# A change to a kernel

A Trainium2 kernel in Tile for eight cores. Each change is traced through the code before it is run; then its result is given, and at the end why.

## The inputs

From the reference program:

~~~python
kernel_name = 'mk_audio_tower_d1_tok_audfeat1024_r4_675259'
~~~

The reference program's inputs, by name, type and shape, before any split over the cores:

~~~text
x: bfloat16 [8, 750, 256]
L0_tok_W: bfloat16 [256, 768]
L0_tok_b: bfloat16 [256]
L0_attn_Wk: bfloat16 [256, 256]
L0_attn_Wq: bfloat16 [256, 256]
L0_attn_Wv: bfloat16 [256, 256]
L0_attn_Wp: bfloat16 [256, 256]
L0_attn_bp: bfloat16 [256]
L0_ffn_w1: bfloat16 [4, 256, 1024]
L0_ffn_b1: bfloat16 [4, 1024]
L0_ffn_w2: bfloat16 [4, 1024, 256]
L0_ffn_b2: bfloat16 [4, 256]
L0_ffn_wr: bfloat16 [256, 4]
L0_ffn_br: bfloat16 [4]
~~~

## The kernel

This version passes the check below.

~~~python
import numpy as np
import ml_dtypes
import concourse.bass as bass
import concourse.tile as tile
from concourse import mybir
from concourse.libnrt import PhysicalAddress, get_dma_mask_from_physical, logical_to_physical_core_id
BF = mybir.dt.bfloat16
F32 = mybir.dt.float32
ACT = mybir.ActivationFunctionType
ALU = mybir.AluOpType
AX = mybir.AxisListType
ENG = mybir.EngineType
T = 744
TS = [128, 128, 128, 128, 128, 104]
Q0 = [0, 384]
QN = [384, 360]
EXP_SET = "natural_log_exp_and_others"
GELU_SET = "gelu_and_others"
def input_shard_spec():
    return {"x": (("core_a", "core_b", "hbm"), None, None)}
def _consts():
    ident = np.eye(128, dtype=np.float32)
    mix = np.zeros((3, 128, 128), np.float32)
    onesp = np.zeros((3, 128, 128), np.float32)
    for k in range(3):
        for a in range(4):
            for b in range(4):
                if a != b:
                    mix[k, 32 * a, 32 * b + k] = 1.0
        for b in range(4):
            onesp[k, 0:4, 32 * b + k] = 1.0
    row0 = np.zeros((128, 128), np.float32)
    row0[0, :] = 1.0
    return np.concatenate([ident, row0, *mix, *onesp], axis=1).astype(ml_dtypes.bfloat16)
def _cf():
    p = np.arange(128)
    even = ((p % 32) < 16).astype(np.float32)
    tri = np.zeros((4, 4), np.float32)
    for e in range(4):
        for j in range(e):
            tri[e, j] = 1.0
    eps = np.full((128, 1), 1e-5, np.float32)
    hm = (p[:, None] // 16 == np.arange(8)[None, :]).astype(np.float32)
    return np.concatenate(
        [even[:, None], 1 - even[:, None], np.tile(tri.reshape(1, 16), (128, 1)), eps, hm], axis=1
    ).astype(np.float32)
def kernel(tc, ins, outs):
    nc = tc.nc
    out = outs[0]
    x = ins["x"]
    V, S, G, PE = nc.vector, nc.scalar, nc.gpsimd, nc.tensor
    cdram = nc.inline_tensor(_consts(), name="kconst_bf")
    cfdram = nc.inline_tensor(_cf(), name="kconst_f")
    with (
        tc.sbuf_pool(name="per", bufs=1) as per,
        tc.sbuf_pool(name="work", bufs=2) as work,
        tc.sbuf_pool(name="slow", bufs=1) as slow,
        tc.psum_pool(name="psS", bufs=2) as psS,
        tc.psum_pool(name="psO", bufs=1) as psO,
        tc.psum_pool(name="psM", bufs=1) as psM,
        tc.psum_pool(name="psF", bufs=2) as psF,
    ):
        cb = per.tile([128, 8, 128], BF, name="cb")
        cf = per.tile([128, 27], F32, name="cf")
        xs = per.tile([128, 6, 256], BF, name="xs")
        tw = per.tile([128, 2, 768], BF, name="tw")
        aw = per.tile([128, 4, 2, 256], BF, name="aw")
        w1 = [per.tile([128, 2, 1024], BF, name=f"w1_{e}") for e in range(4)]
        w2 = [per.tile([128, 8, 256], BF, name=f"w2_{e}") for e in range(4)]
        b1r = per.tile([32, 128], BF, name="b1r")
        b2r = per.tile([4, 256], BF, name="b2r")
        wr = per.tile([128, 2, 4], BF, name="wr")
        bb = per.tile([128, 2, 256], BF, name="bb")
        bbc = per.tile([128, 256], BF, name="bbc")
        bpb = per.tile([128, 256], BF, name="bpb")
        brb = per.tile([128, 4], BF, name="brb")
        xT = [per.tile([128, 2, 512], BF, name="xTa"), per.tile([128, 2, 384], BF, name="xTb")]
        twT = per.tile([128, 6, 256], BF, name="twT")
        awT = [per.tile([128, 2, 256], BF, name=f"awT{i}") for i in range(4)]
        h = [per.tile([128, 256], F32, name=f"h{i}") for i in range(6)]
        h2 = [per.tile([128, 256], F32, name=f"hr{i}") for i in range(6)]
        lgs = [per.tile([128, 3, 4], F32, name=f"lgs{i}") for i in range(2)]
        sels = [per.tile([128, 3, 4], F32, name=f"sels{i}") for i in range(2)]
        anchor = [per.tile([128, 1], F32, name=f"anc{i}") for i in range(2)]
        hn = [per.tile([128, 3, 256], BF, name=f"hn{i}") for i in range(2)]
        hnT = [per.tile([128, 2, 384], BF, name=f"hnT{i}") for i in range(2)]
        qT = [per.tile([128, 2, 384], BF, name=f"qT{i}") for i in range(2)]
        kM = [per.tile([128, 2, 8, 384], BF, name=f"kM{i}") for i in range(2)]
        v1 = [per.tile([128, 3, 16, 17], BF, name=f"v1_{i}") for i in range(2)]
        b1c = per.tile([128, 32], F32, name="b1c")
        gpad = per.tile([128, 32], BF, name="gpad")
        cg = per.tile([128, 256], BF, name="cg")
        dmat = per.tile([128, 3, 256], BF, name="dmat")
        y = [per.tile([128, 3, 256], BF, name=f"y{i}") for i in range(2)]
        yT = [per.tile([128, 2, 384], BF, name=f"yT{i}") for i in range(2)]
        xnT = [per.tile([128, 2, 384], BF, name=f"xnT{i}") for i in range(2)]
        gt = [per.tile([128, 3, 4], F32, name=f"gt{i}") for i in range(2)]
        gp = [per.tile([128, 4, 32], BF, name=f"gp{i}") for i in range(2)]
        ot = [per.tile([128, 3, 256], BF, name=f"ot{i}") for i in range(2)]
        hT = [[per.tile([128, 8, 384], BF, name=f"hT{e}")] for e in range(4)]
        rcs = [per.tile([128, 2, 3, 8, 1], F32, name=f"rc{i}") for i in range(2)]
        flag = [per.tile([1, 1], mybir.dt.int32, name=f"flag{i}") for i in range(2)]
        Pt = [per.tile([128, 2, 384], BF, name=f"P{i}") for i in range(8)]
        pcount = [0]
        every = per.tile([128, 7, 6, 256], BF, name="every")
        warm = per.tile([128, 512], BF, name="warm")
        V.memset(warm[:], 0.0)
        nc.sync.dma_start(xs[:, 0:2, :], x[0, 0:256, :].rearrange("(t p) d -> p t d", p=128))
        nc.scalar.dma_start(cb[:, 0:2, :], cdram[:, 0:256].rearrange("p (k c) -> p k c", c=128))
        nc.sync.dma_start(xs[:, 2:4, :], x[0, 256:512, :].rearrange("(t p) d -> p t d", p=128))
        nc.scalar.dma_start(tw[:], ins["L0_tok_W"][:, :].rearrange("(c p) d -> p c d", p=128))
        nc.scalar.dma_start(b1r[:], ins["L0_ffn_b1"][:, :].rearrange("e (m p) -> (e m) p", p=128))
        for i, n in ((0, "Wq"), (1, "Wk"), (2, "Wv"), (3, "Wp")):
            nc.sync.dma_start(aw[:, i, :, :], ins["L0_attn_" + n][:, :].rearrange("(c p) d -> p c d", p=128))
        V.memset(bb[:], 0.0)
        G.dma_start(cf[:], cfdram[:, :])
        nc.sync.dma_start(bb[0:1, 0, :], ins["L0_tok_b"][:].unsqueeze(0))
        nc.sync.dma_start(xs[:, 4, :], x[0, 512:640, :])
        nc.sync.dma_start(xs[0:110, 5, :], x[0, 640:750, :])
        nc.sync.dma_start(bb[0:1, 1, :], ins["L0_attn_bp"][:].unsqueeze(0))
        nc.sync.dma_start(bbc[:], ins["L0_tok_b"][:].unsqueeze(0).broadcast_to([128, 256]))
        nc.sync.dma_start(wr[:], ins["L0_ffn_wr"][:, :].rearrange("(c p) e -> p c e", p=128))
        nc.sync.dma_start(brb[:], ins["L0_ffn_br"][:].unsqueeze(0).broadcast_to([128, 4]))
        for e in range(4):
            nc.sync.dma_start(w1[e][:], ins["L0_ffn_w1"][e, :, :].rearrange("(c p) h -> p c h", p=128))
        nc.sync.dma_start(bpb[:], ins["L0_attn_bp"][:].unsqueeze(0).broadcast_to([128, 256]))
        nc.sync.dma_start(b2r[:], ins["L0_ffn_b2"][:, :])
        nc.sync.dma_start(cb[:, 2:8, :], cdram[:, 256:1024].rearrange("p (k c) -> p k c", c=128))
        for e in range(4):
            nc.sync.dma_start(w2[e][:], ins["L0_ffn_w2"][e, :, :].rearrange("(m p) d -> p m d", p=128))
        ident = cb[:, 0, :]
        row0 = cb[:, 1, :]
        onesc = per.tile([128, 1], BF, name="onesc")
        V.memset(onesc[:], 1.0)
        V.memset(v1[0][:, :, :, 16:17], 1.0)
        V.memset(v1[1][:, :, :, 16:17], 1.0)
        for P in Pt:
            G.memset(P[:, :, 232:384], 0.0)
        G.memset(gp[0][:], 0.0)
        G.memset(gp[1][:], 0.0)
        G.memset(ot[1][:, 2, :], 0.0)
        V.memset(rcs[0][:], 1.0)
        V.memset(rcs[1][:], 1.0)
        nhalf = per.tile([128, 3], F32, name="nhalf")
        V.memset(nhalf[:], -0.5)
        man = tc.manual_schedule(engines={ENG.Activation})
        man.__enter__()
        S.preload_act_table_set(GELU_SET)
        def big(dt=F32, n=512):
            return psS.tile([128, 2, n], dt, name="S", tag="S")
        def misc(shape, dt=F32):
            return psM.tile(shape, dt, name="m", tag="m")
        def fbank(shape, dt=F32):
            return psF.tile(shape, dt, name="f", tag="f")
        def obank(shape, dt=F32):
            return psO.tile(shape, dt, name="po", tag="po")
        def xpose_x(g):
            tl = range(0, 4) if g == 0 else range(4, 6)
            if g == 0:
                for c in range(2):
                    p = fbank([128, 512], BF)
                    for k, i in enumerate(tl):
                        PE.transpose(p[:, k * 128:k * 128 + 128], xs[:, i, c * 128:(c + 1) * 128], ident)
                    (V.tensor_copy if c == 0 else S.copy)(xT[0][:, c, :], p[:])
                V.tensor_copy(xT[1][:, :, 0:128], xT[0][:, :, 384:512])
                return
            p = misc([128, 2, 256], BF)
            for c in range(2):
                for k, i in enumerate(tl):
                    n = 128 if i < 5 else 110
                    PE.transpose(p[:, c, k * 128:k * 128 + n], xs[0:n, i, c * 128:(c + 1) * 128], ident[0:n, 0:n])
            V.tensor_copy(xT[1][:, :, 128:366], p[:, :, 0:238])
        def xpose_tw():
            for o in range(2):
                p = misc([128, 768], BF) if o == 0 else obank([128, 768], BF)
                for k in range(6):
                    PE.transpose(p[:, k * 128:(k + 1) * 128], tw[:, o, k * 128:(k + 1) * 128], ident)
                pv = p[:].rearrange("p (k o) -> p k o", k=6)
                if o == 0:
                    V.tensor_copy(twT[:, :, 0:128], pv)
                else:
                    S.copy(twT[:, 0:3, 128:256], pv[:, 0:3, :])
                    S.copy(twT[:, 3:6, 128:256], pv[:, 3:6, :])
        def xpose_aw(w, dve):
            p = big(BF, 1024)
            for m in range(2):
                for o in range(2):
                    for c in range(2):
                        PE.transpose(p[:, m, (c * 2 + o) * 128:(c * 2 + o + 1) * 128], aw[:, w + m, o, c * 128:(c + 1) * 128], ident)
            for m in range(2):
                (V.tensor_copy if dve else S.copy)(awT[w + m][:].rearrange("p c q -> p (c q)"), p[:, m, 0:512])
        lnw = {}
        def conv_tile(hf, k):
            if k == 0:
                lnw[hf] = (work.tile([128, 3, 6], F32, name="st"), work.tile([128, 3, 2], F32, name="mv"))
                if hf == 1:
                    V.memset(lnw[hf][1][:], 1.0)
            st, mv = lnw[hf]
            n = TS[3 * hf + k]
            hk = h[3 * hf + k]
            if (hf, k) in ((0, 2), (1, 0)):
                p = big()[:, 0, 0:256]
            else:
                p = fbank([128, 256])
            pk = p[0:n, :]
            if hf == 0:
                PE.matmul(pk, row0[:, 0:n], bb[:, 0, :], start=True, stop=False)
            for j in range(3):
                for c in range(2):
                    t0 = k * 128 + 3 * j
                    PE.matmul(pk, xT[hf][:, c, t0:t0 + n], twT[:, j * 2 + c, :], start=(hf == 1 and j == 0 and c == 0), stop=(j == 2 and c == 1))
            if hf == 0:
                V.bn_stats(st[0:n, k, :], pk)
                V.bn_aggr(mv[0:n, k, :], st[0:n, k, :])
                if k == 2:
                    ln1_rs(0)
                S.copy(hk[0:n, :], pk)
            else:
                V.tensor_tensor(hk[0:n, :], pk, bbc[0:n, :], op=ALU.add)
                V.bn_stats(st[0:n, k, :], hk[0:n, :])
                V.bn_aggr(mv[0:n, k, :], st[0:n, k, :])
        def ln1_rs(hf):
            mv = lnw[hf][1]
            rs = work.tile([128, 3], F32, name="rs")
            S.activation(rs[:], mv[:, :, 1], ACT.Ln, bias=cf[:, 18:19])
            S.activation(rs[:], rs[:], ACT.Exp, scale=-0.5)
            lnw[hf] = lnw[hf] + (rs,)
        def ln1(hf):
            if hf == 1:
                ln1_rs(hf)
            st, mv, rs = lnw[hf]
            for k in range(3):
                n = TS[3 * hf + k]
                V.tensor_scalar(hn[hf][0:n, k, :], h[3 * hf + k][0:n, :], mv[0:n, k, 0:1], rs[0:n, k:k + 1], op0=ALU.subtract, op1=ALU.mult)
        def xpose(dst, src, hf, psum):
            for c in range(2):
                for k in range(3):
                    n = TS[3 * hf + k]
                    PE.transpose(psum[:, c, k * 128:k * 128 + n], src[0:n, k, c * 128:(c + 1) * 128], ident[0:n, 0:n])
            V.tensor_copy(dst[:, :, 0:QN[hf]], psum[:, :, 0:QN[hf]])
        def qk(hf, hg):
            n = QN[hf]
            for w in (1, 0):
                p = fbank([128, 384])
                for c in range(2):
                    PE.matmul(p[:, 0:n], awT[w][:, c, hg * 128:(hg + 1) * 128], hnT[hf][:, c, 0:n], start=(c == 0), stop=(c == 1))
                if w == 0:
                    if hf == 0 and hg == 0:
                        S.copy(qT[hf][:, hg, 0:n], p[:, 0:n])
                    else:
                        V.tensor_copy(qT[hf][:, hg, 0:n], p[:, 0:n])
                else:
                    kk = work.tile([128, 384], BF, name="kk")
                    V.tensor_copy(kk[:, 0:n], p[:, 0:n])
                    for hl in range(8):
                        V.tensor_scalar(kM[hf][:, hg, hl, 0:n], kk[:, 0:n], cf[:, 19 + hl:20 + hl], None, op0=ALU.mult)
        def vproj(hf):
            for k in range(3):
                n = TS[3 * hf + k]
                p = fbank([128, 256])
                for c in range(2):
                    PE.matmul(p[0:n, :], hnT[hf][:, c, k * 128:k * 128 + n], awT[2][:, c, :], start=(c == 0), stop=(c == 1))
                V.tensor_copy(v1[hf][0:n, k, :, 0:16], p[0:n, :].rearrange("p (h d) -> p h d", h=16))
        UNITS = [
            [[(0, 0, 384)], [(1, 128, 256), (2, 256, 128)]],
            [[(0, 0, 360)], [(1, 0, 360)], [(2, 0, 360)], [(3, 0, 360)], [(4, 128, 232), (5, 256, 104)]],
        ]
        po_t = {}
        po_new = set()
        def unit_qk(hf, hg, pr, u):
            st = big()
            for a in range(2):
                off = 0
                for (kt, qo, n) in UNITS[hf][u]:
                    kn = TS[kt]
                    PE.matmul(
                        st[0:kn, a, off:off + n],
                        kM[kt // 3][:, hg, 2 * pr + a, (kt % 3) * 128:(kt % 3) * 128 + kn],
                        qT[hf][:, hg, qo:qo + n],
                        start=True, stop=True, skip_group_check=True,
                    )
                    off += n
            return st
        def unit_exp(hf, u, st, P):
            off = 0
            for (kt, qo, n) in UNITS[hf][u]:
                kn = TS[kt]
                S.activation(P[0:kn, :, off:off + n], st[0:kn, :, off:off + n], ACT.Exp, scale=0.25)
                if kt >= 3 * hf:
                    G.affine_select(
                        P[0:kn, :, off:off + kn], P[0:kn, :, off:off + kn],
                        pattern=[[0, 2], [1, kn]], compare_op=ALU.is_ge, fill=0.0, base=0, channel_multiplier=-1,
                    )
                off += n
        def av(hf, hg, pr, u, P):
            if (hf, hg) not in po_t:
                po_t[hf, hg] = psO.tile([128, 3, 136], F32, name="po", tag="po")
                po_new.add((hf, hg))
            po = po_t[hf, hg]
            for a in range(2):
                hl = 2 * pr + a
                off = 0
                for (kt, qo, nn) in UNITS[hf][u]:
                    kn = TS[kt]
                    for qt in range(qo // 128, 3):
                        g = hf * 3 + qt
                        c0 = off + qt * 128 - qo
                        PE.matmul(
                            po[:, qt, hl * 17:hl * 17 + 17],
                            P[0:kn, a, c0:c0 + 128],
                            v1[kt // 3][0:kn, kt % 3, hg * 8 + hl, :],
                            start=(hf, hg) in po_new, stop=(kt == g), skip_group_check=True,
                        )
                        po_new.discard((hf, hg))
                    off += nn
        def norm(hf, hg):
            po = po_t[hf, hg]
            pv = po[:].rearrange("p t (h d) -> p t h d", d=17)
            rc = rcs[hf][:, hg]
            for (a, b, n) in ([(0, 3, 128)] if hf == 0 else [(0, 2, 128), (2, 3, 104)]):
                V.reciprocal(rc[0:n, a:b], pv[0:n, a:b, :, 16:17])
                V.tensor_tensor(
                    y[hf][0:n, a:b, hg * 128:(hg + 1) * 128].rearrange("p t (h d) -> p t h d", d=16),
                    pv[0:n, a:b, :, 0:16], rc[0:n, a:b].broadcast_to([n, b - a, 8, 16]), op=ALU.mult)
        def check(hf):
            r = rcs[hf][:].rearrange("p a b c d -> p (a b c d)")
            mm = work.tile([128, 2], F32, name="mm")
            ok = work.tile([128, 2], F32, name="ok")
            bad = work.tile([128, 1], BF, name="bad")
            V.tensor_reduce(mm[:, 0:1], r, axis=AX.X, op=ALU.max)
            V.tensor_reduce(mm[:, 1:2], r, axis=AX.X, op=ALU.min)
            V.tensor_scalar(ok[:, 0:1], mm[:, 0:1], 1e20, None, op0=ALU.is_le)
            V.tensor_scalar(ok[:, 1:2], mm[:, 1:2], 1e-30, ok[:, 0:1], op0=ALU.is_ge, op1=ALU.mult)
            V.tensor_scalar(bad[:], ok[:, 1:2], -1.0, 1.0, op0=ALU.mult, op1=ALU.add)
            pf = misc([1, 1])
            PE.matmul(pf[:], bad[:], onesc[:], start=True, stop=True)
            V.tensor_copy(flag[hf][:], pf[:])
        def safe_attention(hf):
            wk = [min(384, T - 384 * b) for b in range(hf + 1)]
            with tc.For_i(0, 8, 1) as hl:
                for hg in range(2):
                    for qt in range(3):
                        g = 3 * hf + qt
                        n = TS[g]
                        st = big()
                        for b in range(hf + 1):
                            w = min(wk[b], 128 * (g + 1) - 384 * b)
                            PE.matmul(st[0:n, b, 0:w], qT[hf][:, hg, qt * 128:qt * 128 + n],
                                      kM[b][:, hg, bass.ds(hl, 1), 0:w].rearrange("p h t -> p (h t)"), start=True, stop=True)
                        nk = min(T, 128 * (g + 1))
                        sc = slow.tile([128, 768], F32, name="sc")
                        for b in range(hf + 1):
                            w = min(wk[b], nk - 384 * b)
                            V.tensor_copy(sc[0:n, 384 * b:384 * b + w], st[0:n, b, 0:w])
                        G.affine_select(sc[0:n, 128 * g:128 * g + n], sc[0:n, 128 * g:128 * g + n], pattern=[[-1, n]],
                                        compare_op=ALU.is_ge, fill=-3e38, base=0, channel_multiplier=1)
                        mx = work.tile([128, 1], F32, name="mx")
                        V.tensor_reduce(mx[0:n], sc[0:n, 0:nk], axis=AX.X, op=ALU.max)
                        V.tensor_scalar(sc[0:n, 0:nk], sc[0:n, 0:nk], mx[0:n], None, op0=ALU.subtract)
                        pq = slow.tile([128, 768], BF, name="pq")
                        S.activation(pq[0:n, 0:nk], sc[0:n, 0:nk], ACT.Exp, scale=0.25)
                        pt = psS.tile([128, 8, 128], BF, name="S", tag="S")
                        for kt in range(g + 1):
                            kn = TS[kt]
                            PE.transpose(pt[0:kn, kt, 0:n], pq[0:n, 128 * kt:128 * kt + kn], ident[0:n, 0:n])
                        ptb = slow.tile([128, 6, 128], BF, name="ptb")
                        if g == 5:
                            V.tensor_copy(ptb[:, 0:5, 0:n], pt[:, 0:5, 0:n])
                            V.tensor_copy(ptb[0:104, 5, 0:n], pt[0:104, 5, 0:n])
                        else:
                            V.tensor_copy(ptb[:, 0:g + 1, 0:n], pt[:, 0:g + 1, 0:n])
                        po = misc([128, 17])
                        for kt in range(g + 1):
                            kn = TS[kt]
                            PE.matmul(po[0:n, :], ptb[0:kn, kt, 0:n], v1[kt // 3][0:kn, kt % 3, bass.ds(hl + 8 * hg, 1), :].rearrange("p h d -> p (h d)"), start=(kt == 0), stop=(kt == g))
                        rq = work.tile([128, 1], F32, name="rq")
                        V.reciprocal(rq[0:n], po[0:n, 16:17])
                        V.tensor_scalar(y[hf][0:n, qt, bass.ds(hl * 16 + 128 * hg, 16)], po[0:n, 0:16], rq[0:n], None, op0=ALU.mult)
        def guard(hf):
            nonlocal man
            man.__exit__(None, None, None)
            rv = nc.values_load(flag[hf][:], min_val=0, max_val=128)
            with tc.If(rv != 0, preferred_fallthrough_block=False):
                S.preload_act_table_set(EXP_SET)
                safe_attention(hf)
                S.preload_act_table_set(GELU_SET)
                for c in range(2):
                    y_xpose(hf, c)
                mv, rs = proj(hf)
                xn = ln2(hf, mv, rs)
                xn_xpose(hf, xn)
            man = tc.manual_schedule(engines={ENG.Activation})
            man.__enter__()
            S.copy(anchor[hf][:], xnT[hf][:, 0, 0:1])
        def y_xpose(hf, c):
            pt = misc([128, 384], BF)
            for k in range(3):
                n = TS[3 * hf + k]
                PE.transpose(pt[:, k * 128:k * 128 + n], y[hf][0:n, k, c * 128:(c + 1) * 128], ident[0:n, 0:n])
            V.tensor_copy(yT[hf][:, c, 0:QN[hf]], pt[:, 0:QN[hf]])
        def proj(hf):
            st = work.tile([128, 3, 6], F32, name="st")
            mv = work.tile([128, 3, 2], F32, name="mv")
            rs = work.tile([128, 3], F32, name="rs")
            if hf == 1:
                V.memset(mv[:], 1.0)
            for k in range(3):
                i = 3 * hf + k
                n = TS[i]
                p = ((obank, misc, fbank)[k] if hf == 1 else fbank)([128, 256])[0:n, :]
                if hf == 0:
                    PE.matmul(p, row0[:, 0:n], bb[:, 1, :], start=True, stop=False, skip_group_check=True)
                for c in range(2):
                    PE.matmul(p, yT[hf][:, c, k * 128:k * 128 + n], awT[3][:, c, :], start=(hf == 1 and c == 0), stop=(c == 1), skip_group_check=True)
                V.tensor_tensor(h2[i][0:n, :], p, h[i][0:n, :], op=ALU.add)
                V.bn_stats(st[0:n, k, :], h2[i][0:n, :])
                V.bn_aggr(mv[0:n, k, :], st[0:n, k, :])
            return mv, rs
        def ln2(hf, mv, rs):
            G.tensor_scalar(rs[:], mv[:, :, 1], 1e-5, None, op0=ALU.add)
            G.tensor_tensor(rs[:], rs[:], nhalf[:], op=ALU.pow)
            xn = work.tile([128, 3, 256], BF, name="xn")
            for k in range(3):
                i = 3 * hf + k
                n = TS[i]
                V.tensor_scalar(xn[0:n, k, :], h2[i][0:n, :], mv[0:n, k, 0:1], rs[0:n, k:k + 1], op0=ALU.subtract, op1=ALU.mult)
            return xn
        def xn_xpose(hf, xn):
            pt = misc([128, 2, 384], BF)
            xpose(xnT[hf], xn, hf, pt)
        def router(hf):
            lg, sel = lgs[hf], sels[hf]
            if hf == 1:
                V.memset(lg[:], 0.0)
            pl = misc([128, 3, 4])
            for k in range(3):
                n = TS[3 * hf + k]
                for c in range(2):
                    PE.matmul(pl[0:n, k, :], xnT[hf][:, c, k * 128:k * 128 + n], wr[:, c, :], start=(c == 0), stop=(c == 1))
            for (a, b, n) in ([(0, 3, 128)] if hf == 0 else [(0, 2, 128), (2, 3, 104)]):
                V.tensor_tensor(lg[0:n, a:b, :], pl[0:n, a:b, :], brb[0:n].unsqueeze(1).broadcast_to([n, b - a, 4]), op=ALU.add)
            cmp = work.tile([128, 3, 4, 4], F32, name="cmp")
            eq = work.tile([128, 3, 4, 4], F32, name="eq")
            sm = work.tile([128, 3, 1], F32, name="sm")
            sl_ = work.tile([128, 3, 4], F32, name="sl_")
            lj = lg[:].unsqueeze(2).broadcast_to([128, 3, 4, 4])
            le = lg[:].unsqueeze(3).broadcast_to([128, 3, 4, 4])
            tri = cf[:, 2:18].rearrange("p (a b) -> p a b", a=4).unsqueeze(1).broadcast_to([128, 3, 4, 4])
            V.tensor_tensor(cmp[:], lj, le, op=ALU.is_gt)
            V.tensor_tensor(eq[:], lj, le, op=ALU.is_equal)
            V.tensor_tensor(eq[:], eq[:], tri, op=ALU.mult)
            V.tensor_tensor(cmp[:], cmp[:], eq[:], op=ALU.add)
            V.tensor_reduce(sel[:], cmp[:], axis=AX.X, op=ALU.add)
            V.tensor_scalar(sel[:], sel[:], 1.5, None, op0=ALU.is_lt)
            V.tensor_tensor(sl_[:], sel[:], lg[:], op=ALU.mult)
            V.tensor_reduce(sm[:], sl_[:], axis=AX.X, op=ALU.add)
            V.scalar_tensor_tensor(lg[:], lg[:], 2.0, sm[:].broadcast_to([128, 3, 4]), op0=ALU.mult, op1=ALU.subtract)
        def gates(hf):
            sel = sels[hf]
            th = work.tile([128, 3, 4], F32, name="th")
            S.activation(th[:], lgs[hf][:], ACT.Tanh, scale=0.5)
            V.tensor_scalar(th[:], th[:], 0.5, 0.5, op0=ALU.mult, op1=ALU.add)
            V.tensor_tensor(gt[hf][:], th[:], sel[:], op=ALU.mult)
            V.tensor_copy(gp[hf][:, :, 0:3], gt[hf][:].rearrange("p t e -> p e t"))
        def base(hf):
            p = misc([128, 128], BF)
            PE.transpose(p[:], gp[hf][:].rearrange("p a b -> p (a b)"), ident)
            gT = work.tile([128, 128], BF, name="gT")
            V.tensor_copy(gT[:], p[:])
            for k in range(3):
                n = TS[3 * hf + k]
                p2 = misc([128, 256])
                PE.matmul(p2[:], gT[:], dmat[:, k, :], start=True, stop=True)
                V.tensor_tensor(h2[3 * hf + k][0:n, :], p2[0:n, :], h2[3 * hf + k][0:n, :], op=ALU.add)
        def expert_consts(a, b):
            if a == 0:
                st["pc"] = misc([128, 256])
                PE.matmul(st["pc"][:], warm[:, 0:128], warm[:, 0:256], start=True, stop=False, skip_group_check=True)
            pc = st["pc"]
            for m in range(a, b):
                for e in range(4):
                    PE.matmul(pc[32 * e:32 * e + 1, :], gpad[:, e * 8 + m:e * 8 + m + 1], w2[e][:, m, :], start=False, stop=(m == 7), tile_position=(0, 32 * e), skip_group_check=True)
            if b == 8:
                V.tensor_copy(cg[:], pc[:])
        def dmats():
            for k in range(3):
                pd = misc([128, 256])
                PE.matmul(pd[:], cb[:, 2 + k, :], cg[:], start=True, stop=False)
                PE.matmul(pd[:], cb[0:4, 5 + k, :], b2r[:], start=False, stop=True)
                V.tensor_copy(dmat[:, k, :], pd[:])
        def b1prep():
            pb = misc([128, 32], BF)
            PE.transpose(pb[:], b1r[:], ident[0:32, 0:32])
            V.tensor_copy(b1c[:], pb[:])
        def ffn1(hf, e, mp):
            qn = QN[hf]
            p = big()
            for a in range(2):
                m = 2 * mp + a
                for c in range(2):
                    PE.matmul(p[:, a, 0:qn], w1[e][:, c, m * 128:(m + 1) * 128], xnT[hf][:, c, 0:qn], start=(c == 0), stop=(c == 1))
            for a in range(2):
                m = 2 * mp + a
                S.activation(hT[e][0][:, m, 0:qn], p[:, a, 0:qn], ACT.Gelu, bias=b1c[:, e * 8 + m:e * 8 + m + 1])
        def ffn2_mm(hf, e, k, bank):
            n = TS[3 * hf + k]
            p = bank([128, 256])
            for m in range(8):
                PE.matmul(p[0:n, :], hT[e][0][:, m, k * 128:k * 128 + n], w2[e][:, m, :], start=(m == 0), stop=(m == 7))
            return p
        def ffn2_add(hf, e, k, p):
            i = 3 * hf + k
            n = TS[i]
            o = h2[i][0:n, :] if e < 3 else ot[hf][0:n, k, :]
            V.scalar_tensor_tensor(o, p[0:n, :], gt[hf][0:n, k, e:e + 1], h2[i][0:n, :], op0=ALU.mult, op1=ALU.add)
        def ffn2(hf, e, k):
            ffn2_add(hf, e, k, ffn2_mm(hf, e, k, fbank))
        pw = fbank([128, 512])
        for _ in range(7):
            PE.matmul(pw[:], warm[:, 0:128], warm[:], start=True, stop=True)
        xpose_x(0)
        xpose_tw()
        xpose_aw(0, True)
        b1prep()
        S.activation(gpad[:], b1c[:], ACT.Gelu)
        S.preload_act_table_set(EXP_SET)
        conv_tile(0, 0)
        xpose_x(1)
        conv_tile(0, 1)
        conv_tile(0, 2)
        ln1(0)
        xpose_aw(2, False)
        conv_tile(1, 0)
        for c in range(2):
            p = misc([128, 384], BF) if c == 0 else obank([128, 384], BF)
            for k in range(3):
                PE.transpose(p[:, k * 128:k * 128 + 128], hn[0][:, k, c * 128:(c + 1) * 128], ident)
            (V.tensor_copy if c == 0 else S.copy)(hnT[0][:, c, :], p[:])
        qk(0, 0)
        fillers = []
        def fill(n=1):
            for _ in range(n):
                if fillers:
                    fillers.pop(0)()
        pend = []
        def flush(keep=0):
            while len(pend) > keep:
                for f in pend.pop(0):
                    f()
        def block(hf, hg, d):
            return [(hf, hg, d, u) for u in range(len(UNITS[hf]))]
        def attn(seq):
            def scores(v):
                hf, hg, d, u = v
                return [unit_qk(hf, hg, pr, u) for pr in (2 * d, 2 * d + 1)]
            sts = scores(seq[0])
            for i, (hf, hg, d, u) in enumerate(seq):
                prs = (2 * d, 2 * d + 1)
                Ps = [Pt[(pcount[0] + k) % 8] for k in range(2)]
                pcount[0] += 2
                for st, P in zip(sts, Ps):
                    unit_exp(hf, u, st, P)
                if i + 1 < len(seq):
                    sts = scores(seq[i + 1])
                flush(1)
                fill(1)
                todo = []
                pend.append(todo)
                for pr, P in zip(prs, Ps):
                    todo.append(lambda hf=hf, hg=hg, pr=pr, P=P, u=u: av(hf, hg, pr, u, P))
                if d == 1 and u == len(UNITS[hf]) - 1:
                    todo.append(lambda hf=hf, hg=hg: norm(hf, hg))
                    todo.append(lambda hf=hf, hg=hg: y_xpose(hf, hg))
                    if (hf, hg) == (0, 1):
                        todo.append(lambda hf=hf: check(hf))
        fillers += [lambda: (vproj(0), conv_tile(1, 1)), lambda: (qk(0, 1), conv_tile(1, 2)), lambda: None, lambda: None, lambda: (ln1(1), xpose(hnT[1], hn[1], 1, misc([128, 2, 384], BF))),
                    lambda: qk(1, 0), lambda: vproj(1)]
        st = {}
        def f_proj(hf):
            st["mv"] = proj(hf)
        def f_ln2(hf):
            st["xn"] = ln2(hf, *st["mv"])
            if hf == 1:
                xn_xpose(hf, st["xn"])
        fillers += [lambda: None, lambda: qk(1, 1), lambda: f_proj(0), lambda: expert_consts(0, 4), lambda: (f_ln2(0), expert_consts(4, 8)), lambda: None, lambda: None, lambda: None, lambda: xn_xpose(0, st['xn'])]
        d1 = block(1, 0, 1)
        attn(block(0, 0, 0) + block(0, 0, 1) + block(0, 1, 0) + block(0, 1, 1) + block(1, 0, 0) + d1[:3])
        S.preload_act_table_set(GELU_SET)
        guard(0)
        for k in range(3):
            n = TS[3 + k]
            V.tensor_tensor(h[3 + k][0:n, :], h[3 + k][0:n, :], bpb[0:n, :], op=ALU.add)
        for mp in range(4):
            ffn1(0, 0, mp)
        router(0)
        gates(0)
        for e in range(1, 3):
            for mp in range(4):
                ffn1(0, e, mp)
            if e == 1:
                dmats()
                base(0)
        S.preload_act_table_set(EXP_SET)
        fillers += [lambda: None] * 2
        fillers += [lambda e=e, k=k: ffn2(0, e, k) for e in range(3) for k in range(3)]
        attn(d1[3:] + block(1, 1, 0) + block(1, 1, 1))
        flush()
        f_proj(1)
        check(1)
        f_ln2(1)
        S.preload_act_table_set(GELU_SET)
        for mp in range(4):
            ffn1(0, 3, mp)
        fill(99)
        pl = [ffn2_mm(0, 3, k, (fbank, fbank, obank)[k]) for k in range(3)]
        guard(1)
        for k in range(3):
            ffn2_add(0, 3, k, pl[k])
        for mp in range(4):
            ffn1(1, 0, mp)
        router(1)
        gates(1)
        base(1)
        for e in range(1, 4):
            for mp in range(4):
                ffn1(1, e, mp)
                if e < 3 and mp < 3:
                    ffn2(1, e - 1, mp)
                if e == 3 and mp in (1, 3):
                    ffn2(1, 2, mp // 2)
        ffn2(1, 3, 0)
        ffn2(1, 3, 1)
        ffn2(1, 2, 2)
        ffn2(1, 3, 2)
        man.__exit__(None, None, None)
        parts = [(0, 0, 3), (1, 0, 1), (1, 1, 2), (1, 2, 3)]
        def root_of(arm):
            base = arm.logical - arm.logical % 8
            return logical_to_physical_core_id(base, arm.node_id_4, trn_type="TRN2")
        with tc.collective(replica_groups=[list(range(8))], shared_outs=[every[:]], sems=len(parts)) as cc:
            for arm in tc.SwitchCoreId([ENG.Pool, ENG.SP, ENG.Activation], n=512):
                rank = arm.logical % 8
                dst = root_of(arm)
                if rank != 0:
                    pa = PhysicalAddress.from_phys(dst, node_id=arm.node_id_4)
                    mask = get_dma_mask_from_physical(arm.pa.phys, dst)
                    for i, (hf, a, b) in enumerate(parts):
                        cc.remote_dma(
                            every[:, rank - 1, 3 * hf + a:3 * hf + b, :].rearrange("p t d -> p (t d)"),
                            ot[hf][:, a:b, :].rearrange("p t d -> p (t d)"),
                            remote_sem=cc.sems[i], pid=pa.pnc, routing_id=pa.rid, dma_engine_mask=mask)
                else:
                    cc.wait_entry_barrier(synchronizes=[every[:]])
                    total = sum(
                        get_dma_mask_from_physical(
                            logical_to_physical_core_id(arm.logical + r, arm.node_id_4, trn_type="TRN2"), dst).bit_count()
                        for r in range(1, 8))
                    for i, (hf, a, b) in enumerate(parts):
                        for t in range(a, b):
                            g = 3 * hf + t
                            n = TS[g]
                            nc.scalar.dma_start(out[0, g * 128:g * 128 + n, :], ot[hf][0:n, t, :])
                        cc.wait_inc(cc.sems[i], total, acquire=[every[:, :, 3 * hf + a:3 * hf + b, :]])
                        for t in range(a, b):
                            g = 3 * hf + t
                            n = TS[g]
                            nc.sync.dma_start(out[1:8, g * 128:g * 128 + n, :].rearrange("r p d -> p r d"), every[0:n, :, g, :])
~~~

## The check

Each version is built for the chip and then run in the instruction-level simulator with its race detector on. The run must end, and the outputs must be finite and agree with the reference within bounds. A version can fail by a data race, a semaphore race, a deadlock, NaN or inf, wrong values, a read of memory that it has not written, or a refusal by the build. The simulator fills memory that was never written with NaN and refuses most reads of bytes that still belong to an earlier tile. Tile gives a tile its slot at its first write; tiles of one tag take their slots in the order in which the code first writes them, while other ready work may be reordered; a deadlock over slots is found when the kernel is built.

## Change 1, to the kernel above

~~~diff
--- before.py
+++ after.py
@@ -386,19 +386,22 @@
                 S.preload_act_table_set(GELU_SET)
                 for c in range(2):
                     y_xpose(hf, c)
-                mv, rs = proj(hf)
+                mv, rs = proj(hf, (misc,) * 3)
                 xn = ln2(hf, mv, rs)
                 xn_xpose(hf, xn)
             man = tc.manual_schedule(engines={ENG.Activation})
             man.__enter__()
-            S.copy(anchor[hf][:], xnT[hf][:, 0, 0:1])
+            if hf == 0:
+                S.copy(anchor[hf][:], xnT[hf][:, 0, 0:1])
+            else:
+                S.copy(ot[0][:, :, 0], xnT[hf][:, 0, 0:3])
         def y_xpose(hf, c):
             pt = misc([128, 384], BF)
             for k in range(3):
                 n = TS[3 * hf + k]
                 PE.transpose(pt[:, k * 128:k * 128 + n], y[hf][0:n, k, c * 128:(c + 1) * 128], ident[0:n, 0:n])
             V.tensor_copy(yT[hf][:, c, 0:QN[hf]], pt[:, 0:QN[hf]])
-        def proj(hf):
+        def proj(hf, banks=None):
             st = work.tile([128, 3, 6], F32, name="st")
             mv = work.tile([128, 3, 2], F32, name="mv")
             rs = work.tile([128, 3], F32, name="rs")
@@ -407,7 +410,7 @@
             for k in range(3):
                 i = 3 * hf + k
                 n = TS[i]
-                p = ((obank, misc, fbank)[k] if hf == 1 else fbank)([128, 256])[0:n, :]
+                p = (banks or ((fbank,) * 3, (obank, misc, fbank))[hf])[k]([128, 256])[0:n, :]
                 if hf == 0:
                     PE.matmul(p, row0[:, 0:n], bb[:, 1, :], start=True, stop=False, skip_group_check=True)
                 for c in range(2):
~~~

### Trace

1. Hunks in order.
   - guard: the `proj` inside the If now gets `(misc,) * 3`, so its three PSUM tiles take tag "m" of psM (one slot) instead of psF, or psO/psM/psF.
   - guard tail: for hf 0 `anchor[0]` is written as before. For hf 1 the ACT copy goes from `xnT[1][:, 0, 0:3]` into `ot[0][:, :, 0]`.
   - proj: new parameter `banks=None`, and the bank is picked by `(banks or (...)[hf])[k]`.

2. Expression in proj. With `banks=None`, the tuple indexed by hf gives `(fbank,)*3` for hf 0 and `(obank, misc, fbank)` for hf 1, then `[k]`. So `f_proj(0)` and `f_proj(1)` keep their old banks. With `(misc,)*3` the `or` stops at the triple and `[k]` is misc each time. The call shape stays `[128, 256]` F32, 1024 bytes, inside one 2 KiB bank.

3. Does one psM slot serve three tiles in a row? For k = 0 the matmuls write p, then `V.tensor_tensor(h2[i][0:n, :], p, ...)` is its last reader, and the tile is released. k = 1 and k = 2 repeat this, the last with n = 104 for hf 1. The prior misc user is `y_xpose(hf, 1)`, released by its copy to yT; the next is `xn_xpose`. No misc tile has to survive another's first write here.

4. Is a misc tile held from outside across the If? The long one is `st["pc"]`, from `expert_consts(0, 4)` to the `cg` copy at b == 8. The first attn sequence has 8 + 5 + 3 = 16 units, each with `fill(1)`, and there are 7 + 9 = 16 fillers, so pc is finished before `guard(0)`. Before `guard(1)` the last misc users are `f_proj(1)`, `check(1)` and `xn_xpose`, all with their readers traced. Nothing keeps the slot.

5. New ordering on `ot[0]`. `ffn2_add(0, 3, k, pl[k])` writes `ot[0][0:128, k, :]`, which overlaps column 0, so it follows the ACT copy. That copy reads xnT[1], which the If may write, so it follows the If. Hence the three pl tiles, `(fbank, fbank, obank)`, stay live over the whole If: both psF slots and the psO slot. Does anything in the If ask for those? `safe_attention` uses `big`, `psS.tile` and `misc`; `y_xpose` and `xn_xpose` use misc; `ln2` takes no PSUM; `proj` would have asked for obank and fbank, but now asks for misc. The wait cycle has no edge from the If to pl, which closes the deadlock question.

6. Waiters after the If. Activation is in manual order: copy to ot[0], then the Gelus of `ffn1(1, 0, mp)`. The copy needs only the xnT result and earlier ACT work, none of which needs pl. The first later fbank users are `ffn2(1, 0, mp)`, first written after pl and waiting on `ffn2_add`, which waits on the copy; those adds read h2, gt[0] and pl only. `ffn1(1, 0, mp)` uses psS. The chain ends at finished work.

7. Values. The copy puts xnT numbers in three elements per partition of ot[0]. For k = 0, 1, 2 TS is 128 each, so `scalar_tensor_tensor` with e = 3 overwrites all 256 columns on 128 partitions. The adds' inputs are h2, pl and gt, never ot. The remote and output DMAs follow those adds. Column 0 ends with the right numbers.

8. Operand of the copy: out is `[128, 3]` bf16, step 256 elements in SBUF; in is `[128, 3]` bf16, contiguous. ScalarE reads and writes SBUF, and partitions come from dim 0. xnT[1] columns 0 to 2 lie within the 360 written by `xpose`, outside the If as well, through `f_ln2(1)`. No unwritten byte is read.

9. Cross-engine write after write, ACT then DVE on ot[0]: tracked tile accesses, so a semaphore is generated. The PSUM banks of pl are separate from psM's and psS's, so matmuls in the If touch other banks than the pending tiles.

10. `anchor[1]` is now never written or read. An unused four-byte tile starts no access; its missing write has no reader.

11. Weighing: the riskiest access is the write of `ot[0][:, :, 0]`, which pins two psF slots and psO over the If. `proj(hf, (misc,) * 3)` closes it, and the full-row `ffn2_add` closes the values. No fault was found; the forecast is that the version passes.

Verdict before the run: it passes the check (chance of passing: 89 in 100).

### Result

The version passed the check.

## Why change 1 passed

A near version deadlocked:

~~~text
concourse.bass_interp.DeadlockException: Deadlock detected!
Tile po_2077 (needed by I-1860, BassTileConditionalBlock from kernel.py::383) is waiting for a slot of tag 'po' (without tag= or offset=, a tile's tag is its name) of pool 'psO' (bufs=1); all of that tag's slots are held by po_1836.
If the tiles on a line above must be live at the same time, raise bufs= for their tag or give some of them another tag.
Core 0, ins I-2111, InstTensorCopy from kernel.py::397 deadlocked waiting for instruction I-2108, InstTensorCopy from kernel.py::240 to complete in instruction I-2111
[cut]
~~~

From that version to this one:

~~~diff
--- before.py
+++ after.py
@@ -387,5 +387,5 @@
                 for c in range(2):
                     y_xpose(hf, c)
-                mv, rs = proj(hf)
+                mv, rs = proj(hf, (misc,) * 3)
                 xn = ln2(hf, mv, rs)
                 xn_xpose(hf, xn)
@@ -402,5 +402,5 @@
                 PE.transpose(pt[:, k * 128:k * 128 + n], y[hf][0:n, k, c * 128:(c + 1) * 128], ident[0:n, 0:n])
             V.tensor_copy(yT[hf][:, c, 0:QN[hf]], pt[:, 0:QN[hf]])
-        def proj(hf):
+        def proj(hf, banks=None):
             st = work.tile([128, 3, 6], F32, name="st")
             mv = work.tile([128, 3, 2], F32, name="mv")
@@ -411,5 +411,5 @@
                 i = 3 * hf + k
                 n = TS[i]
-                p = ((obank, misc, fbank)[k] if hf == 1 else fbank)([128, 256])[0:n, :]
+                p = (banks or ((fbank,) * 3, (obank, misc, fbank))[hf])[k]([128, 256])[0:n, :]
                 if hf == 0:
                     PE.matmul(p, row0[:, 0:n], bb[:, 1, :], start=True, stop=False, skip_group_check=True)
~~~

The easiest place to break is `S.copy(ot[0][:, :, 0], xnT[hf][:, 0, 0:3])`. It reads what the If may write, and each `ffn2_add(0, 3, k, pl[k])` then overwrites that column of `ot[0]`, so the adds follow the If. They are the readers of the three `pl` tiles `(fbank, fbank, obank)`, which therefore hold both psF slots and the one psO slot across the If.

`proj(hf, (misc,) * 3)` keeps it right: nothing in the If asks for psF or psO any more. It uses psS and psM, and each misc tile is released by its reader before the next.

In the near version `proj(1)` in the If took `(obank, misc, fbank)`. The message says the conditional block needs `po_2077` while `po_1836` holds the slot; `po_1836` is likely `pl[2]`, `po_2077` the k = 0 tile. The waiting I-2111 is likely the new copy, and I-2108 likely the If's `xnT` copy. The deciding rule, a slot freed only after the last access to its tile, is in the Tile model; the message shows the slot held.

In the starting kernel the copy went to `anchor[hf]`, so no add depended on the If and the adds could free the slots first.

On a chip. No chip run of this version is shown, and a pass in the simulator leaves that open.

The trace in hindsight. The forecast was right, by the true cause. Step 5 decided it: it derived the add's dependence on the copy, the three pinned slots, and that the If's `proj` "would have asked for obank and fbank, but now asks for misc". The near version's message confirms the obank half; the fbank half was not run alone. Recounts hold: 8 + 5 + 3 = 16 units, 7 + 9 = 16 fillers, 1024 bytes for `[128, 256]` F32, 128 rows for each of the three tiles, 360 columns in `QN[1]`. The pass settles the open doubts of steps 4 and 6, a held psM slot and a later cycle through `ffn2(1, 0, mp)`.

To carry over. When an edit makes the readers of PSUM tiles wait for a conditional block, list every pool tag first written inside that block and check that none needs a slot those tiles still hold.
